# A change to a kernel

A Trainium2 kernel in Tile. Each change is traced through the code before it is run; then its result is given, and at the end why.

## The inputs

The reference program's inputs, by name, type and shape:

~~~text
L0_attn_x: float32 [1, 2048, 512]
L0_attn_Wq: float32 [2048, 512]
L0_attn_Wk: float32 [512, 512]
L0_attn_Wv: float32 [512, 512]
L0_attn_Wo: float32 [512, 2048]
L0_ffn_w_cls: float32 [64, 512]
L0_ffn_bias: float32 [64]
L0_ffn_w_gate_up: float32 [32, 512, 512]
L0_ffn_w_down: float32 [32, 256, 512]
~~~

## The kernel

This version passes the check below.

~~~python
from contextlib import ExitStack
import concourse.bass as bass
import concourse.tile as tile
from concourse import mybir
from concourse.bass import ts
from concourse.masks import make_identity
from concourse._compat import with_exitstack
F32 = mybir.dt.float32
I32 = mybir.dt.int32
AF = mybir.ActivationFunctionType
ALU = mybir.AluOpType
AX = mybir.AxisListType
PSUM = bass.MemoryType.PSUM
DRAM = bass.MemoryType.DRAM
P = 128
S = 2048
D = 512
H = 16
G = 4
R = H // G
HD = 128
SB = 512
NSB = S // SB
NC = SB // P
KD = D // P
E = 32
EZ = 64
TOPK = 8
CAP = 256
NH = CAP // P
FI = 256
SCALE = 1.5
BIG = 16384.0
NS = E * CAP
XW = D + E
XR = S + P
@with_exitstack
def linattn_moe(
    ctx: ExitStack,
    tc: tile.TileContext,
    x: bass.AP,
    wqT: bass.AP,
    wkT: bass.AP,
    wvT: bass.AP,
    woT: bass.AP,
    wcT: bass.AP,
    bias: bass.AP,
    wgu: bass.AP,
    wdn: bass.AP,
    cosT: bass.AP,
    sinT: bass.AP,
    out: bass.AP,
):
    nc = tc.nc
    dram = ctx.enter_context(tc.tile_pool(name="dram", bufs=1, space=DRAM))
    const = ctx.enter_context(tc.tile_pool(name="const", bufs=1))
    rows = dram.tile([XR, XW], F32, name="rows")
    acc = dram.tile([XR, D], F32, name="acc")
    slots = dram.tile([NS, 1], I32, name="slots")
    ident = const.tile([P, P], F32, name="ident")
    make_identity(nc, ident)
    causal = const.tile([P, P], F32, name="causal")
    nc.gpsimd.memset(causal, 1.0)
    nc.gpsimd.affine_select(
        out=causal, in_=causal, compare_op=ALU.is_ge, fill=0.0, base=0,
        pattern=[[1, P]], channel_multiplier=-1,
    )
    before = const.tile([P, P], F32, name="before")
    nc.gpsimd.memset(before, 1.0)
    nc.gpsimd.affine_select(
        out=before, in_=before, compare_op=ALU.is_gt, fill=0.0, base=0,
        pattern=[[1, P]], channel_multiplier=-1,
    )
    ones = const.tile([P, P], F32, name="ones")
    nc.gpsimd.memset(ones, 1.0)
    mhalf = const.tile([P, NC], F32, name="mhalf")
    nc.gpsimd.memset(mhalf, -0.5)
    off_e = const.tile([P, E], F32, name="off_e")
    nc.gpsimd.iota(off_e, pattern=[[-NH, E]], base=int(BIG), channel_multiplier=0,
                   allow_small_or_imprecise_dtypes=True)
    tok = const.tile([P, S // P], I32, name="tok")
    nc.gpsimd.iota(tok, pattern=[[P, S // P]], base=0, channel_multiplier=1)
    nobody = const.tile([P, NS // P], I32, name="nobody")
    nc.gpsimd.iota(nobody, pattern=[[0, NS // P]], base=S, channel_multiplier=1)
    selcum = const.tile([P, E], F32, name="selcum")
    nc.gpsimd.memset(selcum, 0.0)
    bias_r = const.tile([P, EZ], F32, name="bias_r")
    wc = const.tile([P, KD, EZ], F32, name="wc")
    idx = const.tile([P, NS // P], I32, name="idx")
    slots_v = slots.rearrange("(p j) o -> p (j o)", p=P)
    nc.gpsimd.dma_start(out=slots_v, in_=nobody)
    with ExitStack() as ph:
        wts = ph.enter_context(tc.tile_pool(name="wts", bufs=1))
        blk = ph.enter_context(tc.tile_pool(name="blk", bufs=2))
        xnp = ph.enter_context(tc.tile_pool(name="xnp", bufs=1))
        qkp = ph.enter_context(tc.tile_pool(name="qkp", bufs=2))
        vap = ph.enter_context(tc.tile_pool(name="vap", bufs=NC))
        otp = ph.enter_context(tc.tile_pool(name="otp", bufs=G))
        stp = ph.enter_context(tc.tile_pool(name="stp", bufs=2))
        tmp = ph.enter_context(tc.tile_pool(name="tmp", bufs=2))
        sml = ph.enter_context(tc.tile_pool(name="sml", bufs=2))
        p_tr = ph.enter_context(tc.tile_pool(name="p_tr", bufs=2, space=PSUM))
        p_pj = ph.enter_context(tc.tile_pool(name="p_pj", bufs=2, space=PSUM))
        p_sc = ph.enter_context(tc.tile_pool(name="p_sc", bufs=1, space=PSUM))
        p_o = ph.enter_context(tc.tile_pool(name="p_o", bufs=2, space=PSUM))
        p_ms = ph.enter_context(tc.tile_pool(name="p_ms", bufs=1, space=PSUM))
        def load_block(sb):
            xs = blk.tile([P, NC, D], F32, tag="xs", name=f"xs_{sb}")
            nc.sync.dma_start(out=xs, in_=x[ts(sb, SB), :].rearrange("(c p) d -> p c d", p=P))
            cs = blk.tile([P, SB], F32, tag="cs", name=f"cs_{sb}")
            nc.sync.dma_start(out=cs, in_=cosT[:, ts(sb, SB)])
            sn = blk.tile([P, SB], F32, tag="sn", name=f"sn_{sb}")
            nc.sync.dma_start(out=sn, in_=sinT[:, ts(sb, SB)])
            return xs, cs, sn
        zeros = tmp.tile([P, XW], F32, tag="xw", name="zeros")
        nc.gpsimd.memset(zeros, 0.0)
        nc.gpsimd.dma_start(out=rows[S:XR, :], in_=zeros)
        nc.gpsimd.dma_start(out=acc[S:XR, :], in_=zeros[:, :D])
        blocks = {0: load_block(0)}
        wk = wts.tile([P, KD, G * HD], F32, name="wk")
        nc.sync.dma_start(out=wk, in_=wkT.rearrange("(k p) o -> p k o", p=P))
        wv = wts.tile([P, KD, G * HD], F32, name="wv")
        nc.sync.dma_start(out=wv, in_=wvT.rearrange("(k p) o -> p k o", p=P))
        wq = []
        for g in range(G):
            t = wts.tile([P, KD, R * HD], F32, name=f"wq_{g}")
            nc.sync.dma_start(out=t, in_=wqT[:, ts(g, R * HD)].rearrange("(k p) o -> p k o", p=P))
            wq.append(t)
        wo = wts.tile([P, H, D], F32, name="wo")
        nc.sync.dma_start(out=wo, in_=woT.rearrange("(h p) o -> p h o", p=P))
        nc.sync.dma_start(out=wc, in_=wcT.rearrange("(k p) o -> p k o", p=P))
        nc.sync.dma_start(out=bias_r, in_=bias.to_broadcast([P, EZ]))
        def rstd_of(var, n, name):
            v = sml.tile([P, n], F32, tag=f"lnv{n}", name=f"lnv_{name}")
            nc.vector.tensor_scalar(v, var, 1e-5, None, ALU.add)
            r = sml.tile([P, n], F32, tag=f"lnr{n}", name=f"lnr_{name}")
            nc.gpsimd.tensor_tensor(r, v, mhalf[:, :n], ALU.pow)
            return r
        def norm_block(sb):
            xs, _, _ = blocks[sb]
            mv = sml.tile([P, NC, 2], F32, tag="mv4", name=f"mv_{sb}")
            for c in range(NC):
                st = sml.tile([P, 6], F32, tag="st", name=f"st_{sb}_{c}")
                nc.vector.bn_stats(st, xs[:, c, :])
                nc.vector.bn_aggr(mv[:, c, :], st)
            rstd = rstd_of(mv[:, :, 1], NC, f"{sb}")
            xT = xnp.tile([P, KD, SB], F32, tag="xT", name=f"xT_{sb}")
            for c in range(NC):
                xn = tmp.tile([P, D], F32, tag="row", name=f"xn_{sb}_{c}")
                nc.vector.tensor_scalar(
                    xn, xs[:, c, :], mv[:, c, 0:1], rstd[:, c : c + 1], ALU.subtract, ALU.mult
                )
                pt = p_tr.tile([P, KD, P], F32, tag="tr", name=f"pxt_{sb}_{c}")
                for k in range(KD):
                    nc.tensor.transpose(pt[:, k, :], xn[:, ts(k, P)], ident)
                nc.scalar.copy(xT[:, :, ts(c, P)], pt)
            return xT
        def values(sb, c, xT):
            pv = p_pj.tile([P, G, HD], F32, tag="pj", name=f"pv_{sb}_{c}")
            pvf = pv.rearrange("p g d -> p (g d)")
            for k in range(KD):
                nc.tensor.matmul(pvf, lhsT=xT[:, k, ts(c, P)], rhs=wv[:, k, :],
                                 start=(k == 0), stop=(k == KD - 1))
            va = vap.tile([P, G, HD + 1], F32, tag="va", name=f"va_{sb}_{c}")
            nc.gpsimd.memset(va[:, :, HD : HD + 1], 1.0)
            nc.scalar.copy(va[:, :, :HD], pv)
            return va
        def rope_feature(dst, ps, sb, name):
            _, cs, sn = blocks[sb]
            b = tmp.tile([P, SB], F32, tag="rb", name=f"rb_{name}")
            hh = HD // 2
            nc.vector.tensor_tensor(dst, ps, cs, ALU.mult)
            nc.vector.tensor_tensor(b[:hh], ps[hh:], sn[hh:], ALU.mult)
            nc.vector.tensor_tensor(b[hh:], ps[:hh], sn[:hh], ALU.mult)
            nc.vector.tensor_tensor(dst, dst, b, ALU.add)
            nc.vector.tensor_scalar(b, dst, 0.0, None, ALU.min)
            nc.scalar.activation(b, b, AF.Exp)
            nc.vector.scalar_tensor_tensor(dst, dst, 0.0, b, ALU.max, ALU.add)
        def project(sb, g, xT):
            kT = qkp.tile([P, SB], F32, tag="kT", name=f"kT_{sb}_{g}")
            pk = p_pj.tile([P, SB], F32, tag="pj", name=f"pk_{sb}_{g}")
            for k in range(KD):
                nc.tensor.matmul(pk, lhsT=wk[:, k, ts(g, HD)], rhs=xT[:, k, :],
                                 start=(k == 0), stop=(k == KD - 1))
            rope_feature(kT, pk, sb, f"k{sb}_{g}")
            qT = qkp.tile([P, R, SB], F32, tag="qT", name=f"qT_{sb}_{g}")
            for r in range(R):
                pq = p_pj.tile([P, SB], F32, tag="pj", name=f"pq_{sb}_{g}_{r}")
                for k in range(KD):
                    nc.tensor.matmul(pq, lhsT=wq[g][:, k, ts(r, HD)], rhs=xT[:, k, :],
                                     start=(k == 0), stop=(k == KD - 1))
                rope_feature(qT[:, r, :], pq, sb, f"q{sb}_{g}_{r}")
            return kT, qT
        state = [None] * G
        def attend(sb, g, c, proj, va, oT):
            kT, qT = proj
            n = f"{sb}_{g}_{c}"
            cc = ts(c, P)
            psc = p_sc.tile([P, R, P], F32, tag="sc", name=f"psc_{n}")
            nc.tensor.matmul(psc, lhsT=kT[:, cc], rhs=qT[:, :, cc], start=True, stop=True)
            at = tmp.tile([P, R, P], F32, tag="at", name=f"at_{n}")
            nc.vector.tensor_tensor(at, psc, causal.unsqueeze(1).to_broadcast([P, R, P]), ALU.mult)
            old = state[g]
            osb = tmp.tile([P, R, HD], F32, tag="osb", name=f"osb_{n}")
            for j in range(R // 2):
                po = p_o.tile([P, 2, HD + 1], F32, tag="o", name=f"po_{n}_{j}")
                for i in range(2):
                    r = 2 * j + i
                    nc.tensor.matmul(po[:, i, :], lhsT=at[:, r, :], rhs=va[:, g, :],
                                     start=True, stop=(old is None))
                    if old is not None:
                        nc.tensor.matmul(po[:, i, :], lhsT=qT[:, r, cc], rhs=old,
                                         start=False, stop=True)
                den = sml.tile([P, 2], F32, tag="den", name=f"den_{n}_{j}")
                nc.vector.tensor_scalar(den, po[:, :, HD], 1e-6, None, ALU.add)
                nc.vector.reciprocal(den, den)
                for i in range(2):
                    nc.scalar.mul(osb[:, 2 * j + i, :], po[:, i, :HD], den[:, i : i + 1])
            if sb < NSB - 1 or c < NC - 1:
                pk = p_tr.tile([P, HD], F32, tag="tr", name=f"pk_{n}")
                nc.tensor.transpose(pk, kT[:, cc], ident)
                kk = tmp.tile([P, HD], F32, tag="kk", name=f"kk_{n}")
                nc.scalar.copy(kk, pk)
                pst = p_ms.tile([P, HD + 1], F32, tag="ms", name=f"pst_{n}")
                nc.tensor.matmul(pst, lhsT=kk, rhs=va[:, g, :], start=True, stop=True)
                new = stp.tile([P, HD + 1], F32, tag=f"st{g}", name=f"state_{n}")
                if old is None:
                    nc.vector.tensor_copy(new, pst)
                else:
                    nc.vector.tensor_tensor(new, pst, old, ALU.add)
                state[g] = new
            pt = p_tr.tile([P, R, P], F32, tag="tr", name=f"pot_{n}")
            for r in range(R):
                nc.tensor.transpose(pt[:, r, :], osb[:, r, :], ident)
            nc.vector.tensor_copy(oT[:, :, cc], pt)
        def output(sb, c, oTs):
            ch = sb * NC + c
            xs, _, _ = blocks[sb]
            px = p_pj.tile([P, D], F32, tag="pj", name=f"px_{ch}")
            for h in range(H):
                nc.tensor.matmul(px, lhsT=oTs[h // R][:, h % R, ts(c, P)], rhs=wo[:, h, :],
                                 start=(h == 0), stop=(h == H - 1))
            x1 = tmp.tile([P, D], F32, tag="row", name=f"x1_{ch}")
            nc.vector.tensor_tensor(x1, px, xs[:, c, :], ALU.add)
            nc.sync.dma_start(out=acc[ts(ch, P), :], in_=x1)
            st = sml.tile([P, 6], F32, tag="st", name=f"st2_{ch}")
            nc.vector.bn_stats(st, x1)
            mv = sml.tile([P, 2], F32, tag="mv", name=f"mv2_{ch}")
            nc.vector.bn_aggr(mv, st)
            rstd = rstd_of(mv[:, 1:2], 1, f"2_{ch}")
            xw = tmp.tile([P, XW], F32, tag="xw", name=f"xw_{ch}")
            nc.vector.tensor_scalar(xw[:, :D], x1, mv[:, 0:1], rstd, ALU.subtract, ALU.mult)
            return xw
        def route(ch, xw):
            pt = p_tr.tile([P, KD, P], F32, tag="tr", name=f"prt_{ch}")
            for k in range(KD):
                nc.tensor.transpose(pt[:, k, :], xw[:, ts(k, P)], ident)
            xrT = tmp.tile([P, KD, P], F32, tag="osb", name=f"xrT_{ch}")
            nc.scalar.copy(xrT, pt)
            pl = p_ms.tile([P, EZ], F32, tag="ms", name=f"pl_{ch}")
            for k in range(KD):
                nc.tensor.matmul(pl, lhsT=xrT[:, k, :], rhs=wc[:, k, :],
                                 start=(k == 0), stop=(k == KD - 1))
            nmx = sml.tile([P, 1], F32, tag="nmx", name=f"nmx_{ch}")
            nc.vector.tensor_reduce(nmx, pl, AX.X, ALU.max, negate=True)
            sc = sml.tile([P, EZ], F32, tag="scr", name=f"scr_{ch}")
            nc.scalar.activation(sc, pl, AF.Exp, bias=nmx)
            sm = sml.tile([P, 1], F32, tag="sm", name=f"sm_{ch}")
            nc.vector.tensor_reduce(sm, sc, AX.X, ALU.add)
            nc.vector.reciprocal(sm, sm)
            nc.vector.tensor_scalar(sc, sc, sm, None, ALU.mult)
            sb_ = sml.tile([P, EZ], F32, tag="sbias", name=f"sbias_{ch}")
            nc.vector.tensor_tensor(sb_, sc, bias_r, ALU.add)
            t8 = sml.tile([P, TOPK], F32, tag="t8", name=f"t8_{ch}")
            nc.vector.max(out=t8, in_=sb_)
            rest = sml.tile([P, EZ], F32, tag="rest", name=f"rest_{ch}")
            nc.vector.match_replace(out=rest, in_to_replace=t8, in_values=sb_, imm_value=-3.0e38)
            sel = sml.tile([P, EZ], F32, tag="sel", name=f"sel_{ch}")
            nc.vector.tensor_tensor(sel, sb_, rest, ALU.not_equal)
            nc.vector.tensor_tensor(sc, sc, sel, ALU.mult)
            ws = sml.tile([P, 1], F32, tag="ws", name=f"ws_{ch}")
            nc.vector.tensor_reduce(ws, sc, AX.X, ALU.add)
            nc.vector.tensor_scalar(ws, ws, 1e-20, None, ALU.add)
            nc.vector.reciprocal(ws, ws)
            nc.vector.tensor_scalar(sc, sc, ws, SCALE, ALU.mult, ALU.mult)
            wz = sml.tile([P, 1], F32, tag="wz", name=f"wz_{ch}")
            nc.vector.tensor_reduce(wz, sc[:, E:], AX.X, ALU.add)
            nc.vector.tensor_scalar(wz, wz, 1.0, None, ALU.add)
            nc.vector.tensor_scalar(xw[:, D:], sc[:, :E], wz, None, ALU.mult)
            nc.sync.dma_start(out=rows[ts(ch, P), :], in_=xw)
            pp = p_ms.tile([P, E], F32, tag="ms", name=f"pp_{ch}")
            nc.tensor.matmul(pp, lhsT=before, rhs=sel[:, :E], start=True, stop=False)
            nc.tensor.matmul(pp, lhsT=ones, rhs=selcum, start=False, stop=True)
            nc.vector.tensor_tensor(selcum, selcum, sel[:, :E], ALU.add)
            pos = sml.tile([P, E], F32, tag="pos", name=f"pos_{ch}")
            nc.vector.tensor_copy(pos, pp)
            hi = sml.tile([P, E], F32, tag="hi", name=f"hi_{ch}")
            nc.vector.tensor_scalar(hi, pos, float(P), float(NS - 1), ALU.is_ge, ALU.mult)
            ad = sml.tile([P, E], F32, tag="ad", name=f"ad_{ch}")
            nc.vector.scalar_tensor_tensor(ad, pos, -float(NS // P), off_e, ALU.mult, ALU.add)
            nc.vector.tensor_tensor(ad, ad, hi, ALU.add)
            ok = sml.tile([P, E], F32, tag="ok", name=f"ok_{ch}")
            nc.vector.scalar_tensor_tensor(ok, pos, float(CAP), sel[:, :E], ALU.is_lt, ALU.mult)
            nc.vector.tensor_tensor(ad, ad, ok, ALU.mult)
            a8 = sml.tile([P, TOPK], F32, tag="a8", name=f"a8_{ch}")
            nc.vector.max(out=a8, in_=ad)
            ai = sml.tile([P, TOPK], I32, tag="ai", name=f"ai_{ch}")
            nc.vector.tensor_scalar(ai, a8, -1.0, BIG, ALU.mult, ALU.add)
            for k in range(TOPK):
                nc.gpsimd.indirect_dma_start(
                    out=slots[:, :],
                    out_offset=bass.IndirectOffsetOnAxis(ap=ai[:, k : k + 1], axis=0),
                    in_=tok[:, ch : ch + 1],
                    in_offset=None,
                    bounds_check=NS - 1,
                    oob_is_err=False,
                )
        xTs = {0: norm_block(0)}
        projs = {(0, 0): project(0, 0, xTs[0])}
        oTs = {}
        waiting = []
        for sb in range(NSB):
            if sb + 1 < NSB:
                blocks[sb + 1] = load_block(sb + 1)
            for g in range(G):
                if g == 0:
                    vas = [values(sb, c, xTs[sb]) for c in range(NC)]
                if g + 1 < G:
                    projs[sb, g + 1] = project(sb, g + 1, xTs[sb])
                elif sb + 1 < NSB:
                    xTs[sb + 1] = norm_block(sb + 1)
                    projs[sb + 1, 0] = project(sb + 1, 0, xTs[sb + 1])
                oT = otp.tile([P, R, SB], F32, tag="oT", name=f"oT_{sb}_{g}")
                oTs[sb, g] = oT
                for c in range(NC):
                    attend(sb, g, c, projs[sb, g], vas[c], oT)
                    if g == G - 1:
                        if c >= 2:
                            route(*waiting.pop(0))
                        if c >= 1:
                            waiting.append((sb * NC + c - 1,
                                            output(sb, c - 1, [oTs[sb, i] for i in range(G)])))
            waiting.append((sb * NC + NC - 1, output(sb, NC - 1, [oTs[sb, i] for i in range(G)])))
            while waiting:
                route(*waiting.pop(0))
    wexp = ctx.enter_context(tc.tile_pool(name="wexp", bufs=4))
    xgp = ctx.enter_context(tc.tile_pool(name="xgp", bufs=6))
    xep = ctx.enter_context(tc.tile_pool(name="xep", bufs=2))
    yp = ctx.enter_context(tc.tile_pool(name="yp", bufs=4))
    q_tr = ctx.enter_context(tc.tile_pool(name="q_tr", bufs=2, space=PSUM))
    q_gu = ctx.enter_context(tc.tile_pool(name="q_gu", bufs=2, space=PSUM))
    q_y = ctx.enter_context(tc.tile_pool(name="q_y", bufs=2, space=PSUM))
    nc.sync.dma_start(out=idx, in_=slots_v)
    def load_expert(e):
        gu = wexp.tile([P, KD, 2 * FI], F32, tag="gu", name=f"gu_{e}")
        nc.sync.dma_start(out=gu, in_=wgu[e].rearrange("(k p) f -> p k f", p=P))
        dn = wexp.tile([P, FI // P, D], F32, tag="dn", name=f"dn_{e}")
        nc.sync.dma_start(out=dn, in_=wdn[e].rearrange("(k p) f -> p k f", p=P))
        return gu, dn
    def gather(e):
        xg = []
        for h in range(NH):
            t = xgp.tile([P, XW], F32, tag="xg", name=f"xg_{e}_{h}")
            nc.gpsimd.indirect_dma_start(
                out=t,
                out_offset=None,
                in_=rows[:, :],
                in_offset=bass.IndirectOffsetOnAxis(ap=idx[:, NH * e + h : NH * e + h + 1], axis=0),
                bounds_check=XR - 1,
            )
            xg.append(t)
        return xg
    gathered = {e: gather(e) for e in range(2)}
    for e in range(E):
        gu, dn = load_expert(e)
        xg = gathered.pop(e)
        xeT = xep.tile([P, KD, CAP], F32, tag="xeT", name=f"xeT_{e}")
        for h in range(NH):
            pt = q_tr.tile([P, KD, P], F32, tag="tr", name=f"pe_{e}_{h}")
            for k in range(KD):
                nc.tensor.transpose(pt[:, k, :], xg[h][:, ts(k, P)], ident)
            nc.vector.tensor_copy(xeT[:, :, ts(h, P)], pt)
        pg = q_gu.tile([P, 2 * FI // P, CAP], F32, tag="gu", name=f"pg_{e}")
        for f in range(2 * FI // P):
            for k in range(KD):
                nc.tensor.matmul(pg[:, f, :], lhsT=gu[:, k, ts(f, P)], rhs=xeT[:, k, :],
                                 start=(k == 0), stop=(k == KD - 1))
        ni = FI // P
        act = xep.tile([P, ni, CAP], F32, tag="act", name=f"act_{e}")
        nc.scalar.activation(act, pg[:, :ni, :], AF.Silu)
        nc.vector.tensor_tensor(act, act, pg[:, ni:, :], ALU.mult)
        if e + 2 < E:
            gathered[e + 2] = gather(e + 2)
        for h in range(NH):
            py = q_y.tile([P, D], F32, tag="y", name=f"py_{e}_{h}")
            for k in range(ni):
                nc.tensor.matmul(py, lhsT=act[:, k, ts(h, P)], rhs=dn[:, k, :],
                                 start=(k == 0), stop=(k == ni - 1))
            y = yp.tile([P, D], F32, tag="y", name=f"y_{e}_{h}")
            nc.scalar.mul(y, py, xg[h][:, D + e : D + e + 1])
            nc.gpsimd.indirect_dma_start(
                out=acc[:, :],
                out_offset=bass.IndirectOffsetOnAxis(ap=idx[:, NH * e + h : NH * e + h + 1], axis=0),
                in_=y,
                in_offset=None,
                bounds_check=XR - 1,
                compute_op=ALU.add,
            )
    nc.sync.dma_start(out=out, in_=acc[:S, :])
def _rope_tables():
    import numpy as np
    inv = np.float32(1.0) / np.power(
        np.float32(10000.0), np.arange(0, HD, 2, dtype=np.float32) / np.float32(HD)
    )
    freqs = np.outer(inv.astype(np.float32), np.arange(S, dtype=np.float32))
    cos, sin = np.cos(freqs), np.sin(freqs)
    return (
        np.ascontiguousarray(np.concatenate([cos, cos], 0), dtype=np.float32),
        np.ascontiguousarray(np.concatenate([sin, -sin], 0), dtype=np.float32),
    )
def kernel(**inputs):
    import numpy as np
    import concourse.bacc as bacc
    from concourse.bass_utils import run_bass_kernel_spmd
    given = {name: np.asarray(a) for name, a in inputs.items()}
    cosT, sinT = _rope_tables()
    arrays = {
        "x": given["L0_attn_x"].reshape(S, D),
        "wqT": given["L0_attn_Wq"].T,
        "wkT": given["L0_attn_Wk"].T,
        "wvT": given["L0_attn_Wv"].T,
        "woT": given["L0_attn_Wo"].T,
        "wcT": given["L0_ffn_w_cls"].T,
        "bias": given["L0_ffn_bias"].reshape(1, EZ),
        "wgu": given["L0_ffn_w_gate_up"],
        "wdn": given["L0_ffn_w_down"],
        "cosT": cosT,
        "sinT": sinT,
    }
    arrays = {f"in_{name}_dram": np.ascontiguousarray(a) for name, a in arrays.items()}
    nc = bacc.Bacc("TRN2", target_bir_lowering=False, num_devices=1)
    args = [
        nc.dram_tensor(name, a.shape, mybir.dt.from_np(a.dtype), kind="ExternalInput").ap()
        for name, a in arrays.items()
    ]
    args.append(nc.dram_tensor("out_0_dram", (S, D), F32, kind="ExternalOutput").ap())
    with tile.TileContext(nc) as tc:
        linattn_moe(tc, *args)
    r = run_bass_kernel_spmd(nc, [arrays], core_ids=[0])
    return r.results[0]["out_0_dram"].reshape(1, S, D)
~~~

## The check

Each version is built for the chip and then run in the instruction-level simulator with its race detector on. The run must end, and the outputs must be finite and agree with the reference within bounds. A version can fail by a data race, a semaphore race, a deadlock, NaN or inf, wrong values, a read of memory that it has not written, or a refusal by the build. The simulator fills memory that was never written with NaN and refuses most reads of bytes that still belong to an earlier tile. Tile gives a tile its slot at its first write; tiles of one tag take their slots in the order in which the code first writes them, while other ready work may be reordered; a deadlock over slots is found when the kernel is built.

## Change 1, to the kernel above

~~~diff
--- before.py
+++ after.py
@@ -27,11 +27,15 @@
 EZ = 64
 TOPK = 8
 CAP = 256
-NH = CAP // P
+Q = 4
+NQ = E // Q
+SL = P // Q
+C2 = SL + P
+NCOL = NQ + 2 * E
 FI = 256
 SCALE = 1.5
 BIG = 16384.0
-NS = E * CAP
+NS = P * NCOL
 XW = D + E
 XR = S + P
 @with_exitstack
@@ -54,7 +58,7 @@
     nc = tc.nc
     dram = ctx.enter_context(tc.tile_pool(name="dram", bufs=1, space=DRAM))
     const = ctx.enter_context(tc.tile_pool(name="const", bufs=1))
-    rows = dram.tile([XR, XW], F32, name="rows")
+    rows = dram.tile([S, XW], F32, name="rows")
     acc = dram.tile([XR, D], F32, name="acc")
     slots = dram.tile([NS, 1], I32, name="slots")
     ident = const.tile([P, P], F32, name="ident")
@@ -76,17 +80,30 @@
     mhalf = const.tile([P, NC], F32, name="mhalf")
     nc.gpsimd.memset(mhalf, -0.5)
     off_e = const.tile([P, E], F32, name="off_e")
-    nc.gpsimd.iota(off_e, pattern=[[-NH, E]], base=int(BIG), channel_multiplier=0,
+    nc.gpsimd.iota(off_e, pattern=[[-1, NQ], [-SL * NCOL, Q]], base=int(BIG), channel_multiplier=0,
                    allow_small_or_imprecise_dtypes=True)
+    off_2 = const.tile([P, E], F32, name="off_2")
+    nc.gpsimd.iota(off_2, pattern=[[1 - 2 * Q, NQ], [SL * NCOL - 2, Q]], base=SL * NCOL - NQ,
+                   channel_multiplier=0, allow_small_or_imprecise_dtypes=True)
+    bits = const.tile([P, E // 2], F32, name="bits")
+    nc.gpsimd.memset(bits[:, 0:1], 1.0)
+    for i in (1, 2, 4, 8):
+        nc.gpsimd.tensor_scalar(bits[:, i : 2 * i], bits[:, :i], float(2 ** i), None, ALU.mult)
+    mine = const.tile([P, Q], F32, name="mine")
+    nc.gpsimd.memset(mine, 0.0)
+    for j in range(Q):
+        nc.gpsimd.memset(mine[ts(j, SL), j : j + 1], 1.0)
     tok = const.tile([P, S // P], I32, name="tok")
     nc.gpsimd.iota(tok, pattern=[[P, S // P]], base=0, channel_multiplier=1)
-    nobody = const.tile([P, NS // P], I32, name="nobody")
-    nc.gpsimd.iota(nobody, pattern=[[0, NS // P]], base=S, channel_multiplier=1)
+    nobody = const.tile([P, NCOL], I32, name="nobody")
+    nc.gpsimd.iota(nobody, pattern=[[0, NCOL]], base=S, channel_multiplier=1)
     selcum = const.tile([P, E], F32, name="selcum")
     nc.gpsimd.memset(selcum, 0.0)
     bias_r = const.tile([P, EZ], F32, name="bias_r")
     wc = const.tile([P, KD, EZ], F32, name="wc")
-    idx = const.tile([P, NS // P], I32, name="idx")
+    idx = const.tile([P, NCOL], I32, name="idx")
+    idx_b = const.tile([SL, Q, NQ], I32, name="idx_b")
+    flags = const.tile([P, 4], I32, name="flags")
     slots_v = slots.rearrange("(p j) o -> p (j o)", p=P)
     nc.gpsimd.dma_start(out=slots_v, in_=nobody)
     with ExitStack() as ph:
@@ -114,7 +131,6 @@
             return xs, cs, sn
         zeros = tmp.tile([P, XW], F32, tag="xw", name="zeros")
         nc.gpsimd.memset(zeros, 0.0)
-        nc.gpsimd.dma_start(out=rows[S:XR, :], in_=zeros)
         nc.gpsimd.dma_start(out=acc[S:XR, :], in_=zeros[:, :D])
         blocks = {0: load_block(0)}
         wk = wts.tile([P, KD, G * HD], F32, name="wk")
@@ -295,9 +311,12 @@
             pos = sml.tile([P, E], F32, tag="pos", name=f"pos_{ch}")
             nc.vector.tensor_copy(pos, pp)
             hi = sml.tile([P, E], F32, tag="hi", name=f"hi_{ch}")
-            nc.vector.tensor_scalar(hi, pos, float(P), float(NS - 1), ALU.is_ge, ALU.mult)
+            nc.vector.tensor_scalar(hi, pos, float(C2), float(P * NCOL - 1), ALU.is_ge, ALU.mult)
+            mi = sml.tile([P, E], F32, tag="mi", name=f"mi_{ch}")
+            nc.vector.scalar_tensor_tensor(mi, pos, float(SL), off_2, ALU.is_ge, ALU.mult)
             ad = sml.tile([P, E], F32, tag="ad", name=f"ad_{ch}")
-            nc.vector.scalar_tensor_tensor(ad, pos, -float(NS // P), off_e, ALU.mult, ALU.add)
+            nc.vector.scalar_tensor_tensor(ad, pos, -float(NCOL), off_e, ALU.mult, ALU.add)
+            nc.vector.tensor_tensor(hi, hi, mi, ALU.add)
             nc.vector.tensor_tensor(ad, ad, hi, ALU.add)
             ok = sml.tile([P, E], F32, tag="ok", name=f"ok_{ch}")
             nc.vector.scalar_tensor_tensor(ok, pos, float(CAP), sel[:, :E], ALU.is_lt, ALU.mult)
@@ -343,69 +362,154 @@
             waiting.append((sb * NC + NC - 1, output(sb, NC - 1, [oTs[sb, i] for i in range(G)])))
             while waiting:
                 route(*waiting.pop(0))
-    wexp = ctx.enter_context(tc.tile_pool(name="wexp", bufs=4))
-    xgp = ctx.enter_context(tc.tile_pool(name="xgp", bufs=6))
-    xep = ctx.enter_context(tc.tile_pool(name="xep", bufs=2))
-    yp = ctx.enter_context(tc.tile_pool(name="yp", bufs=4))
+        pc = p_ms.tile([P, E], F32, tag="ms", name="pc")
+        nc.tensor.matmul(pc, lhsT=ones, rhs=selcum, start=True, stop=True)
+        big = sml.tile([P, 2, 2, E // 2], F32, tag="big", name="big")
+        for i, n in enumerate((SL, C2)):
+            nc.vector.tensor_scalar(big[:, i].rearrange("p a b -> p (a b)"), pc, float(n) + 0.5, None,
+                                    ALU.is_ge)
+        bigf = big.rearrange("p i a b -> p (i a) b")
+        nc.vector.tensor_tensor(bigf, bigf, bits.unsqueeze(1).to_broadcast([P, 4, E // 2]), ALU.mult)
+        bsum = sml.tile([P, 4], F32, tag="bsum", name="bsum")
+        nc.vector.tensor_reduce(bsum, bigf, AX.X, ALU.add)
+        nc.vector.tensor_copy(flags, bsum)
+    wexp = ctx.enter_context(tc.tile_pool(name="wexp", bufs=3 * Q))
+    xgp = ctx.enter_context(tc.tile_pool(name="xgp", bufs=1))
+    xep = ctx.enter_context(tc.tile_pool(name="xep", bufs=3))
+    yp = ctx.enter_context(tc.tile_pool(name="yp", bufs=3))
     q_tr = ctx.enter_context(tc.tile_pool(name="q_tr", bufs=2, space=PSUM))
     q_gu = ctx.enter_context(tc.tile_pool(name="q_gu", bufs=2, space=PSUM))
+    q_ta = ctx.enter_context(tc.tile_pool(name="q_ta", bufs=2, space=PSUM))
     q_y = ctx.enter_context(tc.tile_pool(name="q_y", bufs=2, space=PSUM))
+    xg_b = [xgp.tile([P, XW], F32, name=f"xg_b{i}") for i in range(2)]
+    xg_o = [xgp.tile([P, XW], F32, name=f"xg_o{i}") for i in range(2 * Q)]
+    xg_t = [xgp.tile([P, XW], F32, name=f"xg_t{i}") for i in range(2)]
+    for t in xg_b + xg_o + xg_t:
+        nc.vector.memset(t, 0.0)
     nc.sync.dma_start(out=idx, in_=slots_v)
-    def load_expert(e):
-        gu = wexp.tile([P, KD, 2 * FI], F32, tag="gu", name=f"gu_{e}")
-        nc.sync.dma_start(out=gu, in_=wgu[e].rearrange("(k p) f -> p k f", p=P))
-        dn = wexp.tile([P, FI // P, D], F32, tag="dn", name=f"dn_{e}")
-        nc.sync.dma_start(out=dn, in_=wdn[e].rearrange("(k p) f -> p k f", p=P))
-        return gu, dn
-    def gather(e):
-        xg = []
-        for h in range(NH):
-            t = xgp.tile([P, XW], F32, tag="xg", name=f"xg_{e}_{h}")
-            nc.gpsimd.indirect_dma_start(
-                out=t,
-                out_offset=None,
-                in_=rows[:, :],
-                in_offset=bass.IndirectOffsetOnAxis(ap=idx[:, NH * e + h : NH * e + h + 1], axis=0),
-                bounds_check=XR - 1,
-            )
-            xg.append(t)
-        return xg
-    gathered = {e: gather(e) for e in range(2)}
-    for e in range(E):
-        gu, dn = load_expert(e)
-        xg = gathered.pop(e)
-        xeT = xep.tile([P, KD, CAP], F32, tag="xeT", name=f"xeT_{e}")
-        for h in range(NH):
-            pt = q_tr.tile([P, KD, P], F32, tag="tr", name=f"pe_{e}_{h}")
-            for k in range(KD):
-                nc.tensor.transpose(pt[:, k, :], xg[h][:, ts(k, P)], ident)
-            nc.vector.tensor_copy(xeT[:, :, ts(h, P)], pt)
-        pg = q_gu.tile([P, 2 * FI // P, CAP], F32, tag="gu", name=f"pg_{e}")
-        for f in range(2 * FI // P):
-            for k in range(KD):
-                nc.tensor.matmul(pg[:, f, :], lhsT=gu[:, k, ts(f, P)], rhs=xeT[:, k, :],
+    for j in range(Q):
+        nc.sync.dma_start(out=idx_b[:, j, :], in_=slots_v[ts(j, SL), :NQ])
+    _, words = nc.values_load_multi_w_load_instructions(
+        flags[0:1, :], min_val=0, max_val=65535,
+        skip_runtime_bounds_check_because="a sum of 16 different powers of two below 2^16",
+    )
+    def more(i, e):
+        return (words[2 * i + e // 16] >> (e % 16)) & 1
+    weights = {}
+    def load_group(q):
+        for e in range(Q * q, Q * (q + 1)):
+            gu = wexp.tile([P, KD, 2 * FI], F32, tag="gu", name=f"gu_{e}")
+            nc.sync.dma_start(out=gu, in_=wgu[e].rearrange("(k p) f -> p k f", p=P))
+            dn = wexp.tile([P, FI // P, D], F32, tag="dn", name=f"dn_{e}")
+            nc.sync.dma_start(out=dn, in_=wdn[e].rearrange("(k p) f -> p k f", p=P))
+            weights[e] = gu, dn
+    def gather(t, col):
+        nc.gpsimd.indirect_dma_start(
+            out=t,
+            out_offset=None,
+            in_=rows[:, :],
+            in_offset=bass.IndirectOffsetOnAxis(ap=idx[:, col : col + 1], axis=0),
+            bounds_check=S - 1,
+            oob_is_err=False,
+        )
+    def scatter(y, i):
+        nc.gpsimd.indirect_dma_start(
+            out=acc[:, :],
+            out_offset=bass.IndirectOffsetOnAxis(ap=i, axis=0),
+            in_=y,
+            in_offset=None,
+            bounds_check=XR - 1,
+            compute_op=ALU.add,
+        )
+    def transposed(n, xg):
+        pt = q_tr.tile([P, KD, P], F32, tag="tr", name=f"pe_{n}")
+        for k in range(KD):
+            nc.tensor.transpose(pt[:, k, :], xg[:, ts(k, P)], ident)
+        xeT = xep.tile([P, KD, P], F32, tag="xeT", name=f"xeT_{n}")
+        nc.vector.tensor_copy(xeT, pt)
+        return xeT
+    def up(n, xeT, experts):
+        m = P // len(experts)
+        pu = q_gu.tile([P, 2 * FI], F32, tag="gu", name=f"pu_{n}")
+        for k in range(KD):
+            for j, e in enumerate(experts):
+                nc.tensor.matmul(pu[ts(j, m), :], lhsT=xeT[:, k, ts(j, m)], rhs=weights[e][0][:, k, :],
                                  start=(k == 0), stop=(k == KD - 1))
+        act = xep.tile([P, FI], F32, tag="act", name=f"act_{n}")
+        nc.scalar.activation(act, pu[:, :FI], AF.Silu)
+        nc.vector.tensor_tensor(act, act, pu[:, FI:], ALU.mult)
+        return act
+    def down(n, act, experts, w):
+        m = P // len(experts)
         ni = FI // P
-        act = xep.tile([P, ni, CAP], F32, tag="act", name=f"act_{e}")
-        nc.scalar.activation(act, pg[:, :ni, :], AF.Silu)
-        nc.vector.tensor_tensor(act, act, pg[:, ni:, :], ALU.mult)
-        if e + 2 < E:
-            gathered[e + 2] = gather(e + 2)
-        for h in range(NH):
-            py = q_y.tile([P, D], F32, tag="y", name=f"py_{e}_{h}")
-            for k in range(ni):
-                nc.tensor.matmul(py, lhsT=act[:, k, ts(h, P)], rhs=dn[:, k, :],
+        pa = q_ta.tile([P, ni, P], F32, tag="ta", name=f"pa_{n}")
+        for k in range(ni):
+            nc.tensor.transpose(pa[:, k, :], act[:, ts(k, P)], ident)
+        aT = xep.tile([P, ni, P], F32, tag="aT", name=f"aT_{n}")
+        nc.scalar.copy(aT, pa)
+        py = q_y.tile([P, D], F32, tag="y", name=f"py_{n}")
+        for k in range(ni):
+            for j, e in enumerate(experts):
+                nc.tensor.matmul(py[ts(j, m), :], lhsT=aT[:, k, ts(j, m)], rhs=weights[e][1][:, k, :],
                                  start=(k == 0), stop=(k == ni - 1))
-            y = yp.tile([P, D], F32, tag="y", name=f"y_{e}_{h}")
-            nc.scalar.mul(y, py, xg[h][:, D + e : D + e + 1])
-            nc.gpsimd.indirect_dma_start(
-                out=acc[:, :],
-                out_offset=bass.IndirectOffsetOnAxis(ap=idx[:, NH * e + h : NH * e + h + 1], axis=0),
-                in_=y,
-                in_offset=None,
-                bounds_check=XR - 1,
-                compute_op=ALU.add,
-            )
+        y = yp.tile([P, D], F32, tag="y", name=f"y_{n}")
+        nc.scalar.mul(y, py, w)
+        return y
+    def group_up(q):
+        experts = list(range(Q * q, Q * (q + 1)))
+        xg = xg_b[q % 2]
+        wg = xep.tile([P, Q], F32, tag="wg", name=f"wg_{q}")
+        nc.vector.tensor_tensor(wg, xg[:, D + Q * q : D + Q * (q + 1)], mine, ALU.mult)
+        w = xep.tile([P, 1], F32, tag="w", name=f"w_{q}")
+        nc.vector.tensor_reduce(w, wg, AX.X, ALU.add)
+        return experts, up(f"b{q}", transposed(f"b{q}", xg), experts), w
+    def group_down(q, experts, act, w):
+        y = down(f"b{q}", act, experts, w)
+        for j in range(Q):
+            scatter(y[ts(j, SL), :], idx_b[:, j, q : q + 1])
+    def gather_over(q):
+        for e in range(Q * q, Q * (q + 1)):
+            gather(xg_o[e % (2 * Q)], NQ + 2 * e)
+    def column(e, i):
+        return idx[:, NQ + 2 * e + i : NQ + 2 * e + i + 1]
+    load_group(0)
+    gather(xg_b[0], 0)
+    gather_over(0)
+    load_group(1)
+    gather(xg_b[1], 1)
+    ahead = group_up(0)
+    for q in range(NQ):
+        group = ahead
+        if q + 2 < NQ:
+            load_group(q + 2)
+        if q == 0:
+            group_down(0, *group)
+        if q + 1 < NQ:
+            gather_over(q + 1)
+            ahead = group_up(q + 1)
+            if q + 2 < NQ:
+                gather(xg_b[q % 2], q + 2)
+        for e in range(Q * q, Q * (q + 1)):
+            one = xg_o[e % (2 * Q)]
+            two = xg_t[e % 2]
+            with tc.If(more(1, e)) as cond:
+                gather(two, NQ + 2 * e + 1)
+                ta = transposed(f"{e}_0", one)
+                aa = up(f"{e}_0", ta, [e])
+                tb = transposed(f"{e}_1", two)
+                ab = up(f"{e}_1", tb, [e])
+                ya = down(f"{e}_0", aa, [e], one[:, D + e : D + e + 1])
+                scatter(ya, column(e, 0))
+                yb = down(f"{e}_1", ab, [e], two[:, D + e : D + e + 1])
+                scatter(yb, column(e, 1))
+            with cond.Else():
+                with tc.If(more(0, e)):
+                    ta = transposed(f"{e}_2", one)
+                    aa = up(f"{e}_2", ta, [e])
+                    ya = down(f"{e}_2", aa, [e], one[:, D + e : D + e + 1])
+                    scatter(ya, column(e, 0))
+        if q + 1 < NQ:
+            group_down(q + 1, *ahead)
     nc.sync.dma_start(out=out, in_=acc[:S, :])
 def _rope_tables():
     import numpy as np
~~~

### Trace

1. The diff, hunk by hunk.
- Constants: Q=4, NQ=8, SL=32, C2=160, NCOL=72, NS=9216.
- `rows` shrinks to [2048, 544]; `acc` keeps 2176 rows.
- Const pool: `off_e` is re-patterned; `off_2`, `bits`, `mine`, `idx_b` and `flags` are new; `nobody` and `idx` get 72 columns.
- The zero write to `rows[S:XR]` goes.
- `route`: `hi` gets new constants, `mi` is added, `ad` uses stride 72.
- End of phase one: `pc` (tag `ms`), `big`, `bsum`, `flags`.
- Phase two: `wexp` 12 bufs, twelve fixed gather tiles, `xep` 3, `yp` 3, and four PSUM pools of 2. Register words drive `tc.If`; experts run in groups of four with 32 tokens each, and overflow runs under conditions.

2. Slot addresses. With e = 4q+j, `off_e` is 16384 - q - 2304j. For pos < 32, `ai` = 72·pos + q + 2304j = (32j+pos)·72 + q, which is row 32j+pos, column q.
For pos ≥ 32, `off_2` = 2296 - 7q + 2302j is added to `ad`. Then `ai` = 72·pos - 2304 + 8 + 8q + 2j = 72(pos-32) + 8 + 2e, which is column NQ+2e.
For pos ≥ 160, a further 9215 comes off. Since 72·128 = 9216, the result is 72(pos-160) + 8 + 2e + 1.
Examples: e=31, pos=31 gives 127·72+7 = 9151; pos=159 gives 127·72+70 = 9214; pos=255 gives 95·72+71 = 6911. All are below 9216, and the three column ranges 0..7, even and odd do not overlap.

3. Do unselected entries stay below selected ones in `max`? A selected `ad` with pos < 256 is at least 16384-9215 = 7169, and an unselected one is 0. A zero becomes `ai` = 16384 > NS-1 and is skipped through `oob_is_err=False`. All values are far below 2^24, so fp32 holds them exactly. This closes.

4. The flags. `selcum` is final after the last route, and `pc` with `ones` as stationary puts the expert totals on all partitions. The thresholds 32.5 and 160.5 mean "more than 32" and "more than 160", matching the two overflow columns.
`bits` grows by `bits[:, i : 2 * i]` from `bits[:, :i]`: 1; 2; 4,8; 16..128; 256..32768. These GpSimd operations read and write the same partitions, so each Q7 core depends only on itself, and Tile supplies waits.
`big` is laid out i,a,b, so word 2i+a holds experts 16a..16a+15, and `more` reads `words[2 * i + e // 16] >> (e % 16)`. The largest sum is 65535, inside `max_val`.

5. Gathers of unfilled slots. `nobody` is 2048+p, beyond `bounds_check=S - 1`, so the row is skipped. Does the tile then hold unwritten bytes? `for t in xg_b + xg_o + xg_t: nc.vector.memset(t, 0.0)` writes all twelve in full, including the weight columns. Later a skipped row holds an older token's finite data. Its output goes to `acc` row 2048+p, which `out=acc[S:XR, :]` zeroed and which the output does not copy. `rows` itself is filled by 16 writes of 128 rows × 544 columns, so the removed zero write is not missed.

6. Duplicate scatter indices. The Trainium skill's DMA page says that a repeated destination in one accumulating scatter loses additions. A 128-row tile of four experts can hold one token four times. `scatter(y[ts(j, SL), :], idx_b[:, j, q : q + 1])` sends one expert's 32 rows at a time; tokens are unique within an expert, and dummies 2048+32j+p are unique too. Separate scatters touch the same `acc` tile, so Tile orders them. `idx_b` is [32,4,8], and each j slice is filled from rows 32j..32j+31, columns 0..7, so it pairs with y's rows.

7. The grouped matmuls. `pu[ts(j, m), :]` has 32 partitions starting at 0, 32, 64, 96, K=128, N=512: one bank. The loop has k outside and j inside, so four groups are open in one bank, each with `start=(k == 0)`. Does one start clear another's bits? The Trainium skill's PSUM page puts the zero region at bank × written quadrants, and every j owns one quadrant. All use the full row range, so no different row tiles meet in one bank. `py` is the same with k=0,1. An fp32 column tile is not excluded by any rule stated there.

8. Arithmetic. `pu` is [token, 512] with gate in columns 0..255 and up after them, matching the old f order. `act` is transposed into `pa` [feature, 2, token], copied to `aT`, and used against `dn[:, k, :]`. The weight is `xg[:, D+4q : D+4q+4]` times `mine`, whose column j is one on rows 32j..32j+31. Those memsets start at quadrant boundaries. The `tensor_tensor` inputs both start at partition 0.

9. Reuse of the fixed tiles. `xg_o[e % 8]`: group 0 uses 0..3, group 1 uses 4..7. At q=1 `gather_over(2)` rewrites 0..3 after the q=0 conditions in program order. `xg_b[0]` is regathered for q=2 only after `group_up(0)` read it; `w` was copied out. At q=6 `gather_over(7)` fills 4..7, and at q=7 nothing new is gathered ahead.

10. Slots. `wexp`: q=0 loads group 2 into slots 8..11; q=1 loads group 3, needing group 0, whose last readers are the q=0 conditions already emitted. `act`: `ahead` keeps one across the conditions, and the two-tile branch takes `aa` and `ab`: exactly 3. `xeT` holds at most two. The scheduler takes slots from a free pool, so a long-held `ahead` does not block a ring. `y` needs two in the branch out of 3. In the Else branch one of each is needed. At the boundary `group_down(q+1)` frees `ahead` before `group_up(q+2)`. No cycle appears.

11. PSUM: `tr` 2 KiB, `gu` 2 KiB, `ta` 1 KiB padded to a bank, `y` 2 KiB, two each: 8 banks. Phase one stays at 2+2+1+2+1 = 8, as `pc` shares `ms`.

12. SBUF in phase one, bytes with 32-byte padding: wts 81920, blk 24576, xnp 8192, qkp 20480, vap 8320, otp 32768, stp 4352, tmp 21760, sml (2016 + `mi` 128 + `big` 256 + `bsum` 32)·2 = 4864, const 4640. The total is 211872 against about 208 KiB: about 1,000 bytes remain. It fits, narrowly.
Phase two: wexp 147456, xgp 26112, xep 12480, yp 6144, const 4640 = 196832. It fits.

13. Conditions. `words` are loaded from `flags[0:1, :]` after VectorE wrote them. `tc.If(more(1, e))` gets a masked value and not a comparison; whether the builder takes that as non-zero cannot be read from the printed lines. `cond.Else()` directly follows its If. With count ≤ 32 neither branch runs, and column NQ+2e is all dummies. With 33..160 only `one` is processed. Above 160 both are, and `two` is gathered inside the branch before use. Every accepted token is scattered once.

14. Weighing. No race, unwritten read or wrong index was found. The riskiest access is the four accumulation groups interleaved in one bank, closed by `pu[ts(j, m), :]` giving each its own quadrant. Next is the gather that skips rows, closed by the memset of all twelve tiles. What remains is a build refusal, from the narrow SBUF margin or the bare-value `tc.If`. The forecast is a pass.

Verdict before the run: it passes the check (chance of passing: 77 in 100).

### Result

The version deadlocked.

~~~text
DeadlockException: Deadlock detected!
Tile gu_12_6663 (needed by I-6664, InstDMACopy from kernel.py::402) is waiting for a slot of tag 'gu' of pool 'wexp' (bufs=12); all of that tag's slots are held by gu_0_5968, gu_10_6057, gu_11_6061, gu_1_5972, gu_2_5976, gu_3_5980, gu_4_5999, gu_5_6003, gu_6_6007, gu_7_6011, gu_8_6049, gu_9_6053.
Tile dn_12_6665 (needed by I-6666, InstDMACopy from kernel.py::404) is waiting for a slot of tag 'dn' of pool 'wexp' (bufs=12); all of that tag's slots are held by dn_0_5970, dn_10_6059, dn_11_6063, dn_1_5974, dn_2_5978, dn_3_5982, dn_4_6001, dn_5_6005, dn_6_6009, dn_7_6013, dn_8_6051, dn_9_6055.
Tile act_0_0_6165 (needed by I-6139, BassTileConditionalBlock from kernel.py::495) is waiting for a slot of tag 'act' of pool 'xep' (bufs=3); only 1 of that tag's slots is held (by act_b1_6133), but this control-flow block can't start until as many are free as its body uses.
If the tiles on a line above must be live at the same time, raise bufs= for their tag or give some of them another tag.
  line 551, in kernel: with tile.TileContext(nc) as tc:
~~~

## Trying a fix

Each `tc.If(more(1, e))` block writes three `act` tiles: `aa` and `ab` in the If, `aa` in the Else. `ahead = group_up(1)` comes before the q=0 blocks, and `act_b1_6133` stays held until `group_down(q + 1, *ahead)` after them. The message shows that one held slot of `bufs=3`; two free do not satisfy block I-6139, so its count likely adds both branches. Step 10 counted only the If's two. Expert 0's block therefore never starts and keeps group 0's weights, so `gu_12_6663` and `dn_12_6665` wait behind twelve held slots each; these are consequences. Change 1's `xep` with `bufs=3` sets it off. This repair supplies three free slots beside the held one: four. That keeps `ahead` early; no other tag of which the block first writes a tile is held across it.

~~~diff
--- before.py
+++ after.py
@@ -376,5 +376,5 @@
     wexp = ctx.enter_context(tc.tile_pool(name="wexp", bufs=3 * Q))
     xgp = ctx.enter_context(tc.tile_pool(name="xgp", bufs=1))
-    xep = ctx.enter_context(tc.tile_pool(name="xep", bufs=3))
+    xep = ctx.enter_context(tc.tile_pool(name="xep", bufs=4))
     yp = ctx.enter_context(tc.tile_pool(name="yp", bufs=3))
     q_tr = ctx.enter_context(tc.tile_pool(name="q_tr", bufs=2, space=PSUM))
~~~

With `act_b1` held, three of four `act` slots are free, as many as both branches write. Expert blocks can then start and release group 0's weights for `gu_12` and `dn_12`. A fourth `xep` buffer adds 4160 bytes, giving 200992 of about 212,800 in phase two. Remaining risks are a stricter block count for the two-buffer PSUM tags, and faults the build has hidden so far, such as the interleaved groups or the conditional DMAs. A pass is more likely than not. Chance of passing: 80 in 100.

The patched version passed the check.

The run confirms that `bufs=4` for `xep` cures the fault for the check: the build ends and the outputs agree; it was not run on a chip. It leaves the count rule open: "adds both branches" fails as a plain sum, since tag `tr` has three tiles in the arms and passes with `bufs=2`. The early `ahead` stays. It gives up 4160 bytes of SBUF, though only `act` lacked a slot. Moving `group_up(q + 1)` behind the expert loop would leave all three `act` slots free for the block and so should also mend it, but that was not run.

## Why change 1 failed

The deciding rule comes from the message: a control-flow block can't start until as many slots of a tag are free as its body uses for the tiles that it writes first (at most `bufs`, as tag `tr` shows). Before the change the kernel had no `tc.If`, so each tile waited for its own slot alone and no block reserved several together.

The demand of 3 follows from the held slot and the three `up` calls in the arms. How it is counted is not printed: a plain sum is excluded by the two-buffer PSUM tags, while a sum over the arms capped at `bufs` would fit both.

On a chip. The build stops while the instructions are being ordered, so no program exists and nothing reaches a chip.

On a chip. The build stops while the instructions are being ordered, so no program exists and nothing reaches a chip.

The trace in hindsight. Step 10 went wrong at "the two-tile branch takes `aa` and `ab`: exactly 3". It assumed that mutually exclusive arms share a demand, without testing that assumption. Its "`xeT` holds at most two" counts live tiles and not what the block reserves: that tag, `aT` and the SBUF tag `y` each have three tiles across the arms, and even a reservation of three fits because no early tile of theirs stays held. Its closing "No cycle appears" was false, and step 14 did not list the slots among the remaining risks.

The remark that `group_down(q+1)` frees `ahead` before `group_up(q+2)` is true but looks past the conditions before `group_down(q+1)`, where the wait arises. The printed order of `group_up`, the expert loop and `group_down`, with the three `up` calls in the arms, showed the risk of a missing slot, given the rule that a block reserves before it starts. That the demand is 3 and not 2 is known from the message.

The addresses in step 2 and the byte totals in step 12 hold. Step 13's question about a bare value in `tc.If` did not stop the patched version, which keeps it.

To carry over. When a tile is kept live across a `tc.If` block, do not count on the larger arm alone: the block may reserve up to all `bufs` slots of a tag when its arms together write that many tiles. Give the tag enough slots for the tiles of all arms and, beside them, the tile held across the block, as the repair does. A larger-arm count was one too small here.
